# A change to a kernel

A Trainium2 kernel in raw Bass. Each change is traced through the code before it is run; then its result is given, and at the end why.

## The inputs

From the reference program:

~~~python
kernel_name = 'mk_conv_preact_d2_conv_nchw16_c7ac28'
_drawn_inputs = setup_inputs
def setup_inputs(seed: int = 0):
    np.random.seed(seed)
    _w = jnp.asarray
    def _rec_inputs():
        import jax
        import jax.numpy as jnp
        _gk = jax.random.key(seed)
        x = -0.000125 + 0.9999 * jax.random.normal(jax.random.fold_in(_gk, 1), (8, 16, 512, 512), jnp.float32)
        return x
    x = _rec_inputs()
    def _L0_conv_setup():
        import jax, jax.numpy as jnp
        import numpy as np
        from jax import lax
        K = 3
        P = 1
        _CONV_PAD = K - 1 - P
        def _rconv(a, w):
            return lax.conv_general_dilated(a, w, window_strides=(1, 1), padding=[(_CONV_PAD, _CONV_PAD), (_CONV_PAD, _CONV_PAD)], dimension_numbers=('NCHW', 'OIHW', 'NCHW'))
        key = jax.random.key(seed)
        k1, k2, k3, k4, k5 = jax.random.split(key, 5)
        N, C_IN, C_OUT, H, W = (8, 16, 16, 512, 512)
        x = jax.random.normal(k1, (N, C_IN, H, W), dtype=jnp.float32)
        scale = 1.0 / np.sqrt(C_IN * K * K)
        w_real = jax.random.normal(k2, (C_IN, C_OUT, K, K), dtype=jnp.float32) * scale
        w_imag = jax.random.normal(k3, (C_IN, C_OUT, K, K), dtype=jnp.float32) * scale
        b_real = jax.random.normal(k4, (C_OUT,), dtype=jnp.float32) * scale
        b_imag = jax.random.normal(k5, (C_OUT,), dtype=jnp.float32) * scale
        return {'x': x, 'w_real': w_real, 'w_imag': w_imag, 'b_real': b_real, 'b_imag': b_imag}
    _L0_conv_all = _L0_conv_setup()
    _L0_conv_in = {k: v for k, v in _L0_conv_all.items() if k in ('w_real', 'w_imag', 'b_real', 'b_imag', )}
    del _L0_conv_all
    def _L1_conv_setup():
        import jax, jax.numpy as jnp
        import numpy as np
        from jax import lax
        KERNEL_SIZE = 15
        def _mean_filter(x, k):
            B, C, H, W = x.shape
            pad = k // 2
            kh = jnp.ones((1, 1, k, 1), x.dtype) / k
            kw = jnp.ones((1, 1, 1, k), x.dtype) / k
            xr = x.reshape(B * C, 1, H, W)
            y = lax.conv_general_dilated(xr, kh, (1, 1), [(pad, pad), (0, 0)])
            y = lax.conv_general_dilated(y, kw, (1, 1), [(0, 0), (pad, pad)])
            return y.reshape(B, C, H, W)
        key = jax.random.key(seed)
        x = jax.random.normal(key, (8, 16, 512, 512), dtype=jnp.float32)
        return {'x': x}
    _L1_conv_all = _L1_conv_setup()
    _L1_conv_in = {k: v for k, v in _L1_conv_all.items() if k in ()}
    del _L1_conv_all
    return {
        "x": x,
        "L0_conv_w_real": _L0_conv_in["w_real"],
        "L0_conv_w_imag": _L0_conv_in["w_imag"],
        "L0_conv_b_real": _L0_conv_in["b_real"],
        "L0_conv_b_imag": _L0_conv_in["b_imag"],
    }
def setup_inputs(seed=0):
    import zlib
    import numpy as np
    out = dict(_drawn_inputs(seed))
    spreads = {}
    factors = {'L0_conv_b_real': 200.0, 'L0_conv_b_imag': 200.0}
    for name, (base, spread) in spreads.items():
        noise = np.random.default_rng([zlib.crc32(name.encode()), seed]).standard_normal(out[name].shape)
        drawn = base * np.exp(spread * noise) if base else spread * noise
        out[name] = jnp.asarray(drawn.astype(out[name].dtype))
    for name, factor in factors.items():
        out[name] = (out[name] * factor).astype(out[name].dtype)
    return out
~~~

## The kernel

This version passes the check below. Parts that the changes do not touch are left out, as marked.

~~~python
import itertools
from contextlib import ExitStack
import numpy as np
import concourse.bass as bass
from concourse import mybir
F32 = mybir.dt.float32
F16 = mybir.dt.float16
ALU = mybir.AluOpType
ACT = mybir.ActivationFunctionType
P = 128
B, C, H, W = 8, 16, 512, 512
HB = P // C
HL = HB // 2
HP = P // 2
T = H // HB
GROUP = 2 * HB
HALF = W // 2
NZ = 5
HZ = HALF + 8
K = 15
R = K // 2
EPS = 1e-5
CHUNK = 4
# ... lines 24 to 30 stand in the diff
BOX_SCALE = 16.0
PRIMED = 1
ROW_SCALE = 32.0
MAT_SCALE = 2048.0
TAB_SCALE = 65536.0
NS = 3
USES = [len(range(s, T // 2, NS)) for s in range(NS)]
NU = 3 * C
NV = P
# ... lines 40 to 42 left out
GROUP_T = 4
REC = 12 * HP + P
WRAP_SCALE = 4096.0
LOWER = [("base", 0), ("base", 1), ("cosine", 0), ("cosine", 1), ("cosine", 2),
         ("base", 2), ("wrap", 3), ("sine", 0), ("sine", 1), ("sine", 2)]
UPPER = [("base", 0), ("base", 1), ("sine", 0), ("sine", 1), ("sine", 2),
# ... lines 49 to 56 stand in the diff
    hb, c = p // HP * HL + p % HL, p % HP // HL
    h = (hb[:, None] * T + np.arange(T)[None, :])
    eye = np.eye(P)
    prev = np.zeros((P, P))
    nxt = np.zeros((P, P))
    for m in range(P):
        prev[(hb == hb[m] - 1) & (c == c[m]), m] = 1
        nxt[(hb == hb[m] + 1) & (c == c[m]), m] = 1
    def kern(n):
        n = np.asarray(n)
        odd = n % 2 == 1
        return np.where(odd, 2.0 / W / np.tan(np.pi * np.where(odd, n, 1) / W), 0.0)
# ... lines 69 to 99 left out
    trig = np.stack([np.cos(th * h), np.sin(th * h)], 1)
    virt = np.stack([np.ones_like(h) / H, np.cos(th * h) / H, np.sin(th * h) / H, 0.0 * h], 2)
    box = np.abs(np.arange(BAND)[None, :] - R - np.arange(P)[:, None]) <= R
    out = {
        "ident": eye, "prev": prev, "next_": nxt,
        "group_mean": (c[:, None] // 2 == c[None, :] // 2) / GROUP,
        "hilbert16": split(hil * TAB_SCALE)[..., 0:HALF], "hilbert32": hil,
        "cosw": np.broadcast_to(np.cos(th * wsep), (P, *wsep.shape)),
        "to_virtual": tov, "from_virtual": fromv,
        "ident16": eye, "band16": box,
        "stack_virtual": stackv.reshape(NV, P), "wrap_h16": wrap.reshape(T, P, P),
# ... lines 111 to 116 stand in the diff
        "trig_h": trig, "virt_h": virt,
        "hilbert_kernel": np.tile(kern(np.arange(W)), (P, 1)),
    }
    return {k: np.ascontiguousarray(v, dtype=np.float16 if k.endswith("16") else np.float32)
            for k, v in out.items()}
def build(nc, x, w_real, w_imag, b_real, b_imag, tab, bd_dram, out):
    x_v = x.rearrange("b c (s hl t) w -> b s c hl (t w)", s=2, hl=HL)
    out_v = out.rearrange("b c (s hl t) w -> b s c hl (t w)", s=2, hl=HL)
    with ExitStack() as ctx:
        def sb(name, shape, dt=F32):
            return ctx.enter_context(nc.sbuf_tensor(name, shape, dt))
        def sem(name):
            return ctx.enter_context(nc.semaphore(name))
        img = sb("img", [P, T, W])
        tb = {n: sb(n, list(tab[n].shape), tab[n].dtype) for n in TABLES if n not in IN_DRAM}
        vmat = sb("vmat", [NV, 12, NV], F16)
        cosw, sinw = tb["cosw"][:, :, QUARTER:], tb["cosw"][:, :, 0:HALF]
        arena = sb("arena", [P, 16 * W])
        piece = [arena[:, i * W:(i + 1) * W] for i in range(16)]
        gp_flat = [piece[1 + s].bitcast(F16) for s in range(NG)]
        gp = [piece[1 + s].bitcast(F16).rearrange("p (l j) -> p l j", l=2) for s in range(NG)]
# ... lines 138 to 147 stand in the diff
        q_row = [ob[2][:, s, :].rearrange("p (a j) -> p a j", a=2) for s in range(2)]
        stage = [ob_all[:, 0:3 * W].bitcast(F16), ob_all[:, 3 * W:6 * W].bitcast(F16),
                 arena[:, 12 * W:15 * W].bitcast(F16)]
        STAGED = 12 * HP
        GROUPS = T // GROUP_T
        BY_VECTOR = [g for g in range(GROUPS) if g % 4 == 3]
        STORES = [len(range(s, GROUPS, len(stage))) for s in range(len(stage))]
        assert GROUP_T * STAGED <= 6 * W
        vbase, vrow, vterm = q_row[0], q_row[1], term_row[0]
        hv = [sb(f"hv{l}", [NV, 2, HZ], F16) for l in range(2)]
        bd_all = sb("bd_all", [P, RB, REC], F16)
# ... lines 159 to 166 stand in the diff
        g32 = [piece[0], g32_more[:]]
        xT_more = sb("xT_more", [P, W])
        xT = [row.bitcast(F16).rearrange("p (k m) -> p k m", k=8) for row in (piece[9], xT_more[:])]
        wrap_row = sb("wrap_row", [P, W], F16)
        wrap_high = sb("wrap_high", [P, W], F16)
        block_mat = sb("block_mat", [P, 9, P])
        kappa = sb("kappa", [P, 3, T, 2])
        bias_c = sb("bias_c", [P, 2, T, 2])
        known = sb("known", [P, T, 2])
        half_row = sb("half_row", [P, NG, 2])
# ... lines 177 to 184 stand in the diff
        sc = sb("sc", [P, 28])
        h_odd = ctx.enter_context(nc.psum_tensor("h_odd", [P, W], F32))
        h_ps = ctx.enter_context(nc.psum_tensor("h_ps", [P, 2, W], F32))
        p0_own = [ctx.enter_context(nc.psum_tensor(f"p0_{i}", [P, W], F32)) for i in range(3)]
        p0 = [p0_own[0][:], h_ps[:, 1], p0_own[1][:], p0_own[2][:]]
        p1 = ctx.enter_context(nc.psum_tensor("p1", [P, W], F32))
        p2 = ctx.enter_context(nc.psum_tensor("p2", [P, W], F32))
        uv_ps, c_ps = p0[2], p0[3]
# ... lines 193 to 199 stand in the diff
        loaded = [sem(f"loaded{k}") for k in range(NCH - LAG // CHUNK)]
        loaded_pair = [sem(f"loaded_pair{q}") for q in range(LAG // 2)]
        uvw_ready, uv_summed, rows_counted = sem("uvw_ready"), sem("uv_summed"), sem("rows_counted")
        chain = sem("chain")
        s_mean, s_gmean, s_dev, s_gvar = sem("s_mean"), sem("s_gmean"), sem("s_dev"), sem("s_gvar")
        s_var, s_sd, s_scale, s_vsum, s_vscale = (sem("s_var"), sem("s_sd"), sem("s_scale"),
# ... lines 206 to 226 left out
        p1_ready, p2_ready, p0_ready = sem("p1_ready"), sem("p2_ready"), sem("p0_ready")
        t1_done, t2_done, first_added, q_done, x1_done = (sem("t1_done"), sem("t2_done"), sem("first_added"), sem("q_done"),
                                                      sem("x1_done"))
        x1_counted, half_made, x1_whole, stat_fixed = (sem("x1_counted"), sem("half_made"), sem("x1_whole"),
                                                       sem("stat_fixed"))
        bias_in, bias_added = sem("bias_in"), sem("bias_added")
        base_ready, pool_matrices = sem("base_ready"), sem("pool_matrices")
# ... lines 234 to 243 stand in the diff
        raw = [flat[:, i * 144:(i + 1) * 144].rearrange("p (o a b) -> p o a b", o=C, a=3) for i in range(2)]
        vraw = [flat[:, (2 + i) * 144:(3 + i) * 144].rearrange("p (o a b) -> p o a b", o=C, a=3)
                for i in range(2)]
        aa = flat[:, 576:864].rearrange("p (r f o b) -> p r f o b", r=2, f=3, o=C)
        base = flat[:, 864:1152].rearrange("p (f j o) -> p f j o", f=3, j=6)
        spaced = flat[:, 1152:1152 + 6 * NU].rearrange("p (j m) -> p j m", j=6)
        spaced16 = flat[:, 1440:1440 + 6 * NU].bitcast(F16).rearrange("p (j m) -> p j m", j=12)
        def room(ap, at):
            return ap[:, at:at + T * C].rearrange("p (t o) -> p t o", o=C)
        scratch, scratch_g = room(flat, 2048), room(flat, 4096)
        full = [room(flat, 2048 + T * C), room(ob_all, 0)]
# ... lines 255 to 258 left out
        def wait_rows(engine, b, t):
            if t >= T - LAG:
                engine.wait_ge(loaded_pair[(t - (T - LAG)) // 2], b * 32 + 32)
            elif t % CHUNK == 0:
                engine.wait_ge(loaded[t // CHUNK], b * 32 + 32)
# ... lines 264 to 278 left out
        def _(sp):
            sp.wait_ge(zeroed, 1)
            for i, wr in enumerate((w_real, w_imag)):
                w_flat = wr.rearrange("i o a b -> i (o a b)")
                for k in range(2):
                    sp.dma_start(flat[k * HP:(k + 1) * HP, i * 144:(i + 1) * 144],
                                 w_flat.unsqueeze(1).broadcast_to([C, HL, 144])).then_inc(w_in, 16)
                for k in range(3):
                    sp.dma_start(flat[32 * k:32 * k + C, (2 + i) * 144:(3 + i) * 144], w_flat).then_inc(w_in, 16)
            for i, br in enumerate((b_real, b_imag)):
                sp.dma_start(sc[0:HP:HL, 20 + i:21 + i], br.rearrange("(c o) -> c o", o=1)).then_inc(w_in, 16)
            for n in TABLES:
                if n not in IN_DRAM:
                    sp.dma_start(tb[n][:], tab[n]).then_inc(tab_in, 16)
            def load(b, k):
                for i in range(2):
                    sp.dma_start(img[i * HP:(i + 1) * HP, k * CHUNK:(k + 1) * CHUNK, :].rearrange("p t w -> p (t w)"),
                                 x_v[b, i, :, :, k * CHUNK * W:(k + 1) * CHUNK * W]).then_inc(loaded[k], 16)
            def load_pair(b, t):
                for i in range(2):
                    sp.dma_start(img[i * HP:(i + 1) * HP, t:t + 2, :].rearrange("p t w -> p (t w)"),
                                 x_v[b, i, :, :, t * W:(t + 2) * W]).then_inc(loaded_pair[(t - (T - LAG)) // 2], 16)
            def store(b, j, s):
                sp.wait_ge(row_out, PRIMED + b * T + j * 2 + 2)
                for i in range(2):
                    sp.dma_start(out_v[b, i, :, :, j * (2 * W):(j + 1) * (2 * W)],
                                 ob[s][i * HP:(i + 1) * HP].rearrange("p t w -> p (t w)")).then_inc(stored[s], 16)
# ... lines 306 to 309 left out
            sp.dma_start(bd_dram[:, :, STAGED:REC], tab["wrap_h16"]).then_inc(wrap_stored, 16)
            sp.wait_ge(matrices_made, 2)
            for t in range(T - LAG + CHUNK, T - CHUNK, 2):
                load_pair(0, t)
            sp.wait_ge(vmat_spaced, 1)
            for at in (0, HP):
                for k in range(3):
                    sp.dma_start(vmat[at + k * C:at + (k + 1) * C, :, at:at + NU],
                                 spaced16[32 * k:32 * k + C, :, :]).then_inc(vmat_in, 16)
            for g in range(GROUPS):
                if g == 2:
                    sp.wait_ge(vmat_in, 96)
                    sp.wait_ge(setup_done, 1)
                    for t in range(T - LAG, T - LAG + CHUNK, 2):
                        load_pair(0, t)
                if g in BY_VECTOR:
                    sp.wait_ge(bd_made, BY_VECTOR.index(g) + 1)
                else:
                    sp.wait_ge(bd_made_act, g + 1 - len([v for v in BY_VECTOR if v < g]))
# ... lines 329 to 331 left out
            for s in range(len(stage)):
                sp.wait_ge(bd_stored[s], 16 * STORES[s])
            sp.wait_ge(wrap_stored, 16)
            sp.dma_start(tail, tab["hilbert_kernel"]).then_inc(bias_in, 16)
            def matrices(b):
                def fetch(t, s):
                    sp.dma_start(bd_all[:, s], bd_dram[t]).then_inc(bd_in[s], 16)
                def turn(t, s, first):
                    sp.wait_ge(g_split, b * T + t + (PRIMED + 1))
                    sp.sem_inc(split_seen, 1)
                    if first * NG + s >= 2:
                        sp.wait_ge(h_made, b * T + t + (PRIMED - 1))
                        sp.sem_inc(slot_seen, 1)
                    for i in range(2):
                        sp.dma_start_transpose(xT[s % 2][:, :, (1 - i) * HP:(2 - i) * HP],
                                               gp_flat[s][i * HP:(i + 1) * HP]).then_inc(xt_in[s % 2], 16)
                sp.wait_ge(uv_summed, PRIMED + (b + 1) * NCH)
                for t in range(RB):
                    fetch(t, t)
                for t in range(NG):
                    turn(t, t, 0)
                    if t > RB:
                        sp.wait_ge(p0_ready, b * T + (PRIMED + t - RB))
                        fetch(t - 1, (t - 1) % RB)
                with sp.Fori(1, T // NG) as i:
                    for s in range(NG):
                        turn(i * NG + s, s, 1)
                        sp.wait_ge(p0_ready, b * T + i * NG + (PRIMED + s - RB))
# ... lines 360 to 378 stand in the diff
        def _(pe):
            mm = nc.tensor.matmul
            pe.wait_ge(tab_in, 16 * len(tb))
            def group_mean(n):
                pe.wait_ge(s_mean, n)
                mm(c_ps[:, 16:17], tb["group_mean"][:], sc[:, 0:1], start=True, stop=True).then_inc(s_gmean, 1)
            def group_variance(n):
                pe.wait_ge(s_dev, n)
                mm(c_ps[:, 17:18], tb["group_mean"][:], sc[:, 3:4], start=True, stop=True).then_inc(s_gvar, 1)
            def virtual_scales(b):
                pe.wait_ge(s_scale, b * 2 + 1)
                mm(c_ps[0:NV, 18:20], tb["to_virtual"][:], sc[:, 8:10], start=True, stop=True).then_inc(s_vsum, 1)
# ... lines 391 to 419 left out
            def edge_terms(mat, rows):
                def add(c0, c1, j, z, first, last):
# ... lines 422 to 433 left out
            def sum_part(b, q, part):
                k, r = q * 2 // CHUNK, q * 2 % CHUNK
                if part == 0:
                    wait_rows(pe, b, 2 * q)
                    if r == 0:
                        pe.wait_ge(uvw_ready, b * NCH + k + 1)
                cols = slice(part * HALF, (part + 1) * HALF)
# ... lines 441 to 451 left out
            def front_hilbert(b, i, s, first):
                n = b * T + i * NG + s
                pe.wait_ge(xt_in[s % 2], 32 * (b * (T // 2) + i * (NG // 2) + s // 2 + 1))
                if first * NG + s >= 1:
                    pe.wait_ge(h_split, PRIMED + n - 1)
                hilbert(lambda a: hrow_ps[s % 2][:, a * HALF:(a + 1) * HALF], xT[s % 2], HALF).then_inc(h_made, 1)
            def layer0(b):
# ... lines 459 to 474 left out
                mm(p0[2], tb["stack_virtual"][:], vrow[0:NV, :, :], start=True, stop=True).then_inc(v_stacked, 1)
# ... lines 476 to 478 left out
                def operands(s):
                    def half_terms(bank, j, i3, half, opens, closes):
                        lm, lp = ((0, 0), (0, 1), (1, 0))[i3]
                        rows = slice(half * HP, (half + 1) * HP)
# ... lines 483 to 497 left out
                def late_base(s, steps):
                    half_terms, wrap_terms = operands(s)
                    for i3 in steps:
                        if i3 < 3:
                            half_terms(p0[s % RB], 0, i3, 1, False, False)
                        else:
                            wrap_terms(1, True).then_inc(p0_ready, 1)
                def mix(i, s, first):
# ... lines 506 to 538 left out
                    pe.wait_ge(h_split, PRIMED + n + 1)
                    if first * NG + s >= RB:
                        pe.wait_ge(x1_done, PRIMED + n - (RB - 1))
# ... lines 542 to 544 left out
                    for r in range(10):
                        if r == min(LOWER.index(("cosine", 0)), UPPER.index(("sine", 0))):
                            pe.wait_ge(t1_done, PRIMED + n)
                            pe.wait_ge(t2_done, PRIMED + n)
# ... lines 549 to 575 left out
                for s in range(NG):
                    front(T // NG - 1, s, T // NG - 1)
                    mix(T // NG - 1, s, T // NG - 1)
                pe.wait_ge(p0_half, (b + 1) * T)
                pe.sem_inc(mix_step, 1)
                late_base(NG - 1, range(4))
# ... lines 582 to 628 stand in the diff
                if follow:
                    sum_part(b + 1, (T - LAG) // 2 - 1, 1)
                    for k in range((T - LAG) // CHUNK, NCH):
                        sum_rows(b + 1, k)
                    input_statistics(b + 1)
            for k in range(NCH):
                if k == NCH - SCRATCH // CHUNK:
# ... lines 636 to 645 left out
        def _(act):
            def copy(out_, in_):
                return nc.scalar.activation(out_, in_, ACT.Identity)
# ... lines 649 to 651 left out
            act.wait_ge(tab_in, 16 * len(tb))
            for k, (engine, j) in enumerate(CASTS):
                nth = len([e for e, _ in CASTS[:k] if e == engine])
                act.wait_ge(sums_made if engine == "vector" else sums_made_pool, nth + 1)
                copy(smat[:, :, j], (full if engine == "vector" else full_g)[nth % 2]).then_inc(casted, 1)
            act.wait_ge(casted, len(CASTS))
            act.wait_ge(matrices_made, 2)
            for g in range(GROUPS):
# ... lines 660 to 664 left out
                rows = smat[:, g * GROUP_T:(g + 1) * GROUP_T].rearrange("p t j o -> p (t j o)")
# ... lines 666 to 669 left out
            def virtual_input(b):
                act.wait_ge(uv_summed, PRIMED + (b + 1) * NCH)
                nc.scalar.activation(halves(uv32), parity(uv_ps[:]), ACT.Identity).then_inc(uv_kept, 1)
                act.wait_ge(vxt_made, b + 1)
                copy(uvT, uvT_ps).then_inc(vxt_kept, 1)
            act.wait_ge(bd_made, len(BY_VECTOR))
            act.wait_ge(bd_made_act, GROUPS - len(BY_VECTOR))
            def image(b, follow):
                virtual_input(b)
                deviation(b * 2 + 1)
                act.wait_ge(s_scale, b * 2 + 1)
                act.wait_ge(row_out, PRIMED + b * T)
                def normalise(i, s, first=1):
                    n = b * T + i * NG + s
                    if first > 0:
                        act.wait_ge(p0_ready, PRIMED + n - (NG - 1))
                    row = parity(img[:, i * NG + s, :])
                    if first * NG + s > 0:
                        act.wait_ge(g_split, PRIMED + n - 1)
                    nc.scalar.activation(halves(gp[s][:, 0, :]), row, ACT.Identity, bias=sc[:, 9:10], scale=sc[:, 8:9])
                    nc.scalar.activation(halves(g32[s % 2]), row, ACT.Identity,
                                         bias=sc[:, 9:10], scale=sc[:, 8:9]).then_inc(g_done, 1)
                def keep_hilbert(n, s, first=1):
                    act.wait_ge(h_made, PRIMED + n + 1)
                    if first * NG + s >= RB:
                        act.wait_ge(p0_ready, PRIMED + n - (RB - 1))
# ... lines 696 to 705 left out
                def add_half_row(n, t, s):
                    act.wait_ge(half_made, n + 1)
                    act.sem_inc(half_seen, 1)
                    for a in range(2):
                        row = img[:, t, a:W:2]
                        ins = nc.scalar.activation(row, row, ACT.Identity, bias=half_row[:, s, a:a + 1])
                    ins.then_inc(x1_whole, 1)
                def virtual_base():
                    act.wait_ge(v_mixed, b + 1)
                    act.wait_ge(edge_kept, b + 1)
                    for a in range(2):
                        ins = nc.scalar.activation(vbase[0:NV, a, :], p0[0][0:NV, a * HALF:(a + 1) * HALF], ACT.Identity,
                                                   bias=edge[0:NV, 6 + a:7 + a], scale=unscale[0:NV])
# ... lines 719 to 734 left out
                nc.scalar.activation(wrap_high[:], p0[2], ACT.Identity, scale=sc[:, 27:28]).then_inc(v_high, 1)
# ... lines 736 to 755 left out
                    if t + 1 < T:
                        half_mean(b * T + t + 1, t + 1, (t + 1) % NG, T // NG - 1)
                deviation(b * 2 + 2)
                act.wait_ge(s_scale, b * 2 + 2)
                def scaled(out_, in_, scale, bias=None):
# ... lines 761 to 792 stand in the diff
                            load_next(k * CHUNK, CHUNK, loaded[k])
                        if u >= T - R and u % 2 == 1:
                            load_next(u - R - 2, 2, loaded_pair[(u - (T - R)) // 2])
                            if u >= T - R + 2:
                                load_next(u - 3, 2, loaded_pair[(u - (T - R)) // 2 + 3])
                if follow:
                    load_next(T - 2, 2, loaded_pair[LAG // 2 - 1])
                    act.wait_ge(banded, (b + 1) * T)
            with act.Fori(0, B - 1) as b:
                image(b, True)
            image(B - 1, False)
        @block.vector
        def _(dve):
# ... lines 806 to 811 left out
            dve.sem_inc(uv_summed, PRIMED)
# ... lines 813 to 818 left out
            dve.wait_ge(tab_in, 16 * len(tb))
# ... lines 820 to 863 left out
            for blk, krow, col, swap, sr, si in ((0, 0, 1, False, 1, 1), (0, 0, 2, True, 1, -1),
                                                 (1, 2, 0, False, 1, 1), (2, 2, 0, True, -1, 1)):
                rows = slice(32 * blk, 32 * blk + C)
# ... lines 867 to 869 left out
            V.tensor_tensor(spaced16[:, 6:12], spaced, spaced16[:, 0:6], ALU.subtract).then_inc(vmat_spaced, 1)
            def spread_rows(g):
                if g >= len(stage):
                    dve.wait_ge(bd_stored[g % 3], 16 * (g // 3))
                rows = slice(g * GROUP_T, (g + 1) * GROUP_T)
# ... lines 875 to 887 left out
            for primed in (t1_done, t2_done, first_added, q_done, x1_done, g_split, h_made, h_split, p0_ready,
                           row_out, *stored):
                dve.sem_inc(primed, PRIMED)
            def count_row(b, t):
                if t % 2 == 0:
                    wait_rows(dve, b, t)
                V.bn_stats(stat[:, t, :], img[:, t, :]).then_inc(rows_counted, 1)
# ... lines 895 to 900 left out
            def statistics(n, b, of_input):
# ... lines 902 to 911 left out
                V.scalar_tensor_tensor(sc[:, 3:4], sc[:, 2:3], sc[:, 2:3], sc[:, 1:2],
                                       ALU.mult, ALU.add).then_inc(s_dev, 1)
                dve.wait_ge(s_gvar, n)
                V.tensor_scalar(sc[:, 4:5], c_ps[:, 17:18], EPS, None, ALU.add).then_inc(s_var, 1)
# ... lines 916 to 934 left out
            def scales(b, i):
# ... lines 936 to 966 left out
                V.tensor_tensor(hv[1][:, :, HALF:HALF + 4:3], vedge[:], hv[0][:, :, HALF:HALF + 4:3],
                                ALU.subtract).then_inc(vz_split, 1)
            def layer0(b):
# ... lines 970 to 975 left out
                V.tensor_tensor(img[:, 0, 0:1], img[:, 0, 0:1], bcol[:, 0:1], ALU.add).then_inc(bias_added, 1)
                dve.wait_ge(bias_added, 2 * b + 1)
                dve.wait_ge(bias_in, 16 * b + 16)
                V.scalar_tensor_tensor(img[:, 0, :], tail[:], bcol[:, 1:2], img[:, 0, :],
                                       ALU.mult, ALU.add).then_inc(bias_added, 1)
# ... lines 981 to 992 left out
                V.tensor_tensor(vrow[0:NV], vbase[0:NV], t1[0:NV], ALU.add).then_inc(v_rows, 1)
                def low_hilbert(n, s):
                    dve.wait_ge(h_kept, n + 1)
                    V.scalar_tensor_tensor(hp[s % RB][:, 1], halves(hrow_ps[s % 2]), 1.0 / TAB_SCALE, hp[s % RB][:, 0],
                                           ALU.mult, ALU.subtract).then_inc(h_split, 1)
# ... lines 998 to 1001 left out
                V.scalar_tensor_tensor(known[:, 0, 0:1], bcol[:, 0:1], 1.0 / HALF, known[:, 0, 0:1],
                                       ALU.mult, ALU.add).then_inc(c_kept, 1)
                dve.wait_ge(v_high, b + 1)
                V.scalar_tensor_tensor(wrap_row[:], p0[2], sc[:, 26:27], wrap_high[:],
                                       ALU.mult, ALU.subtract).then_inc(v_wrap, 1)
# ... lines 1007 to 1024 left out
                def wave_terms(n, t, s, first):
                    t1, t2 = term_row[s % 2]
                    if first * NG + s > 1:
                        dve.wait_ge(q_done, PRIMED + n - 1)
# ... lines 1029 to 1040 left out
                def finish_row(n, t, s, first):
                    dve.wait_ge(q_done, PRIMED + n + 1)
                    dve.wait_ge(p0_ready, PRIMED + n + 1)
                    V.scalar_tensor_tensor(parity(img[:, t, :]), halves(p0[s % RB]), unscale, q_row[s % 2],
                                           ALU.mult, ALU.add).then_inc(x1_done, 1)
                    dve.wait_ge(x1_done, PRIMED + n + 1)
                    V.bn_stats(stat[:, t, :], img[:, t, :]).then_inc(x1_counted, 1)
# ... lines 1048 to 1056 left out
                def sum_head(t):
                    dve.wait_ge(x1_whole, b * T + t + 1)
                    if t == 1:
                        ins = V.tensor_tensor(head, img[:, 0, :], img[:, 1, :], ALU.add)
                    else:
                        dve.wait_ge(head_chain, b * (R - 1) + t - 1)
                        ins = V.tensor_tensor(head, head, img[:, t, :], ALU.add)
                    ins.then_inc(head_chain if t < R else presummed, 1)
# ... lines 1065 to 1081 left out
                    finish_row(b * T + t, t, t % NG, T // NG)
                dve.wait_ge(half_made, (b + 1) * T)
                V.scalar_tensor_tensor(parity_mean, parity_mean, 0.5, known[:], ALU.mult, ALU.add).then_inc(stat_fixed, 1)
                dve.wait_ge(stat_fixed, b + 1)
                statistics(b * 2 + 2, b, False)
            def layer1(b, follow):
# ... lines 1088 to 1101 stand in the diff
                        dve.wait_ge(stored[j % NS], PRIMED + 32 * (b * USES[j % NS] + j // NS))
                    dve.wait_ge(banded, b * T + u + 1)
                    V.scalar_tensor_tensor(ob[j % NS][:, u % 2, :], p0[0], 1.0 / (K * K * BOX_SCALE), img[:, u, :],
                                           ALU.mult, ALU.add).then_inc(row_out, 1)
# ... lines 1106 to 1121 stand in the diff
                            counted[0] = t + 1
                add_box(T - 1)
                if follow:
                    for t in range(counted[0], T):
                        count_row(b + 1, t)
            scales(0, 0)
            assert links[0] == FIRST_LINKS, links[0]
            with dve.Fori(0, B - 1) as b:
# ... lines 1130 to 1136 left out
        def _(pool):
            G = nc.gpsimd
            pool.wait_ge(max_w, 1)
            G.partition_all_reduce(sc[:, 1:2], sc[:, 0:1], P, bass.bass_isa.ReduceOp.max).then_inc(max_all, 1)
            pool.wait_ge(tab_in, 16 * len(tb))
            def sum_weights(b, k):
                pool.wait_ge(uv_summed, PRIMED + b * NCH + max(k - 1, 0))
                rows = tb["virt_h"][:, k * CHUNK:(k + 1) * CHUNK, :].rearrange("p t j -> p (t j)")
# ... lines 1145 to 1156 left out
            for n, j in enumerate(range(4, 6)):
                row_sum(G, link, scratch_g, full_g[n % 2], j).then_inc(sums_made_pool, 1)
# ... lines 1159 to 1163 left out
            def layer0(b):
                def split_g(n, s):
                    pool.wait_ge(g_done, n + 1)
                    G.tensor_tensor(gp[s][:, 1, :], g32[s % 2], gp[s][:, 0, :], ALU.subtract).then_inc(g_split, 1)
                def add_terms(n, t, s, first):
                    q = q_row[s % 2]
                    if first * NG + s > 1:
                        pool.wait_ge(x1_done, PRIMED + n - 1)
                    pool.wait_ge(t1_done, PRIMED + n + 1)
                    G.tensor_tensor(q, term_row[s % 2][0], parity(img[:, t, :]), ALU.add).then_inc(first_added, 1)
                    pool.wait_ge(first_added, PRIMED + n + 1)
                    pool.wait_ge(t2_done, PRIMED + n + 1)
                    G.tensor_tensor(q, q, term_row[s % 2][1], ALU.add).then_inc(q_done, 1)
                def presum(n, t):
                    at_r, rows = t - (T - R), R - 1
                    pool.wait_ge(x1_whole, n + 1)
# ... lines 1180 to 1183 left out
                    else:
                        pool.wait_ge(tail_chain, b * (rows - 1) + at_r - 1)
                        ins = G.tensor_tensor(tail, tail, img[:, t, :], ALU.add)
                    ins.then_inc(tail_chain if at_r < rows else presummed, 1)
# ... lines 1188 to 1204 left out
                        slot(i, s, 1)
                for t in range(T - NG, T):
                    slot(t // NG, t % NG, t // NG, sum_t=t - 5 if t - 5 >= T - R else None)
                add_terms(b * T + T - 1, T - 1, (T - 1) % NG, T // NG)
                for t in range(T - 5, T):
# ... lines 1210 to 1226 stand in the diff
            pool.wait_ge(setup_done, 1)
            with pool.Fori(0, B - 1) as b:
                layer0(b)
                layer1(b, True)
            layer0(B - 1)
            layer1(B - 1, False)
_INS = ["x", "L0_conv_w_real", "L0_conv_w_imag", "L0_conv_b_real", "L0_conv_b_imag"]
def kernel(**inputs):
# ... lines 1235 to 1242 left out
    tab = {}
    for name, a in tables().items():
        arrays[f"tab_{name}"] = a
        tab[name] = nc.dram_tensor(f"tab_{name}", a.shape, mybir.dt.from_np(a.dtype), kind="ExternalInput").ap()
# ... lines 1247 to 1251 left out
~~~

## The check

Each version is built for the chip and then run in the instruction-level simulator with its race detector on. The run must end, and the outputs must be finite and agree with the reference within bounds. A version can fail by a data race, a semaphore race, a deadlock, NaN or inf, wrong values, a read of memory that it has not written, or a refusal by the build. The simulator fills memory that was never written with NaN and refuses most reads of bytes that still belong to an earlier tile. The race detector takes semaphore waits and drains, with what follows from them, as order. Queue order serves between TensorE's matmuls and transposes, except in the row-tile case below; on another engine it does not order a compute instruction's write after an earlier compute instruction's read, whatever the distance. It also counts as data races, when nothing orders them, two engines on one PSUM bank and 32-partition quadrant, reads included; two matmuls from different row tiles of one tiling mode into one bank and quadrant; and two Pool instructions in which different Q7 cores both read or both write the same 16 partitions, the cores being counted from each operand's start partition. A wait on an engine's compute instruction covers its earlier compute instructions. Most reads of SBUF or PSUM bytes last written under another tensor's name are refused, padding included.

## Change 1, to the kernel above

~~~diff
--- before.py
+++ after.py
@@ -24,7 +24,9 @@
 NCH = T // CHUNK
 CASTS = [("vector", 0), ("gpsimd", 4), ("vector", 1), ("gpsimd", 5), ("vector", 2), ("vector", 3)]
 SCRATCH = 16
-NDIFF = T - K
+NDIFF = T - 1
+NTURN = 4
+COPIES = 5
 LAG = 16
 NQ = W // P
 BAND = P + 2 * R
@@ -49,8 +51,8 @@
          ("base", 2), ("cosine", 0), ("cosine", 1), ("cosine", 2), ("wrap", 3)]
 TABLES = ["ident", "prev", "next_", "group_mean", "cosw",
           "to_virtual", "from_virtual", "stack_virtual", "low_rows", "c_mask", "trig_h", "trig_swapped", "virt_h",
-          "hilbert_kernel", "hl_mask", "hilbert32", "wrap_h16", "ident16", "hl_mask16", "hb_mask16", "band16", "hilbert16"]
-IN_DRAM = ("hilbert_kernel", "wrap_h16")
+          "hilbert_kernel", "hl_mask", "ends", "no_row", "hilbert32", "wrap_h16", "ident16", "hl_mask16", "hb_mask16", "band16", "hilbert16"]
+IN_DRAM = ("hilbert_kernel", "wrap_h16", "no_row")
 def tables():
     th = 2 * np.pi / W
     p = np.arange(P)
@@ -111,6 +113,7 @@
         "low_rows": np.repeat([low for _, low, _ in kinds], C)[:, None],
         "trig_swapped": np.roll(trig, HP, 0),
         "hl_mask16": (p % HL)[:, None] == np.arange(HL)[None, :],
+        "ends": np.stack([hb == 0, -1.0 * (hb == HB - 1)], 1), "no_row": np.zeros((C, R * W)),
         "hl_mask": (p % HL)[:, None] == np.arange(HL)[None, :],
         "hb_mask16": hb[:, None] == hb[None, :],
         "c_mask": c[:, None] == np.arange(C)[None, :],
@@ -138,10 +141,13 @@
         uv32, uvT = piece[7], piece[8].rearrange("p (k m) -> p k m", k=4)
         hp = [piece[10 + s].bitcast(F16).rearrange("p (l a n) -> p l a n", l=2, a=2) for s in range(RB)]
         smat = arena[:, 0:12 * W].bitcast(F16).rearrange("p (t j o) -> p t j o", t=T, j=12)
-        diff = [piece[s] for s in range(2)]
-        parts = [piece[2 + s].bitcast(F16).rearrange("p (l k m) -> p l k m", l=2, k=NQ) for s in range(2)]
+        diff = [piece[s] for s in (0, 1, 11)]
+        parts = [piece[s].bitcast(F16).rearrange("p (l k m) -> p l k m", l=2, k=NQ) for s in (2, 3, 12)]
         head, tail = piece[14], piece[15]
-        kept_row = [piece[4 + r] for r in range(R - 1)] + [head]
+        across = [piece[4 + r] for r in range(R)]
+        across_all = arena[:, 4 * W:(4 + R) * W]
+        def diff_row(u):
+            return across[u - 1] if u <= R else diff[u % 3] if u < T - R else across[u - (T - R)]
         ob_all = sb("ob_all", [P, NS * 2 * W])
         ob = [ob_all[:, s * 2 * W:(s + 1) * 2 * W].rearrange("p (r w) -> p r w", r=2) for s in range(NS)]
         term_row = [[ob[s][:, i, :].rearrange("p (a j) -> p a j", a=2) for i in range(2)] for s in range(2)]
@@ -159,8 +165,6 @@
         bd = [bd_all[:, s, 0:STAGED].rearrange("p (j m) -> p j m", j=12) for s in range(RB)]
         wrap_mat = [bd_all[:, s, STAGED:REC] for s in range(RB)]
         flat_bd = bd_all[:].rearrange("p s r -> p (s r)").bitcast(F32)
-        turn_mat = {n: flat_bd[:, i * P:(i + 1) * P]
-                    for i, n in enumerate(("ident", "neg_ident", "neg_prev", "next_"))}
         uvw = [flat_bd[:, W + i * 16 * C:W + (i + 1) * 16 * C].rearrange("p (j c) -> p j c", j=16)
                for i in range(2)]
         g32_more = sb("g32_more", [P, W])
@@ -177,8 +181,7 @@
         vmean = sb("vmean", [NV, 2])
         vedge = sb("vedge", [NV, 2, 2])
         vwrap = sb("vwrap", [P, 3, 2])
-        mean_in = sb("mean_in", [P, C])
-        mean_row = sb("mean_row", [P, C])
+        edge_bias = sb("edge_bias", [P, 2])
         edge = sb("edge", [P, 8])
         stat = sb("stat", [P, T, 6])
         parity_mean = stat[:, :, 1:6:3]
@@ -193,7 +196,8 @@
         hrow_ps = [h_ps[:, 0], h_odd[:]]
         uvT_ps = h_odd[:].rearrange("p (k m) -> p k m", k=4)
         c_tab = h_ps[:, 1, 0:3 * P].rearrange("p (i t a) -> p i t a", i=3, a=2)
-        turned_ps = [h_ps[:, s, :].rearrange("p (k m) -> p k m", k=NQ) for s in range(2)]
+        turned_ps = [bank.rearrange("p (k m) -> p k m", k=NQ)
+                     for bank in (h_ps[:, 0, :], h_ps[:, 1, :], h_odd[:], p1[:])]
         tab_in, w_in, zeroed = sem("tab_in"), sem("w_in"), sem("zeroed")
         setup_chain, setup_done = sem("setup_chain"), sem("setup_done")
         vmat_spaced, vmat_in = sem("vmat_spaced"), sem("vmat_in")
@@ -234,10 +238,9 @@
         max_w, max_all = sem("max_w"), sem("max_all")
         moved, presummed, head_ready, tail_ready = sem("moved"), sem("presummed"), sem("head_ready"), sem("tail_ready")
         head_chain, tail_chain = sem("head_chain"), sem("tail_chain")
-        mats_ready, mean_made, mean_spread = sem("mats_ready"), sem("mean_made"), sem("mean_spread")
-        mean_kept, bordered = sem("mean_kept"), sem("bordered")
+        ends_ready, scaled_row = sem("ends_ready"), sem("scaled_row")
+        before_in, after_in = [sem(f"before_in{s}") for s in range(2)], sem("after_in")
         turned, high_done, low_done, banded = sem("turned"), sem("high_done"), sem("low_done"), sem("banded")
-        row_kept = sem("row_kept")
         row_out, stores_held, half_seen = sem("row_out"), sem("stores_held"), sem("half_seen")
         stored = [sem(f"stored{s}") for s in range(NS)]
         flat = img[:, T - SCRATCH:T, :].rearrange("p t w -> p (t w)")
@@ -360,19 +363,45 @@
                         fetch(i * NG + s - 1, (s - 1) % RB)
                 sp.wait_ge(p0_ready, (b + 1) * T + (PRIMED - RB))
                 fetch(T - 1, (T - 1) % RB)
+            def rows_before(b):
+                def shifted(first, rows, signal):
+                    to, at = across_all[:, first * W:(first + rows) * W], T - R + first
+                    of = img[:, at:at + rows, :].rearrange("p t w -> p (t w)")
+                    for hl in range(HL - 1):
+                        sp.dma_start(to[hl + 1:P:HL], of[hl:P:HL]).then_inc(signal, 16)
+                    sp.dma_start(to[HP:P:HL], of[HL - 1:HP:HL]).then_inc(signal, 16)
+                sp.wait_ge(p0_ready, (b + 1) * T + PRIMED)
+                sp.dma_start(across_all[0:HP:HL], tab["no_row"]).then_inc(before_in[0], 16)
+                sp.wait_ge(x1_whole, (b + 1) * T - 3)
+                shifted(0, 4, before_in[0])
+                sp.wait_ge(x1_whole, (b + 1) * T)
+                shifted(4, 3, before_in[1])
+            def rows_after(b):
+                of = img[:, 0:R, :].rearrange("p t w -> p (t w)")
+                sp.wait_ge(turned, b * T + R + 1)
+                for hl in range(HL - 1):
+                    sp.dma_start(across_all[hl:P:HL], of[hl + 1:P:HL]).then_inc(after_in, 16)
+                sp.dma_start(across_all[HL - 1:HP:HL], of[HP:P:HL]).then_inc(after_in, 16)
+                sp.dma_start(across_all[HP + HL - 1:P:HL], tab["no_row"]).then_inc(after_in, 16)
             with sp.Fori(0, B - 1) as b:
                 matrices(b)
+                rows_before(b)
                 for j in range(T // 2):
                     if j == T // 2 - 2:
                         sp.wait_ge(loaded_pair[LAG // 2 - 1], b * 32 + 64)
                         sp.sem_inc(stores_held, 1)
                     store(b, j, j % NS)
+                    if j == 2:
+                        rows_after(b)
                     if j == 4:
                         sp.wait_ge(turned, b * T + 1)
                         sp.dma_start(tail, tab["hilbert_kernel"]).then_inc(bias_in, 16)
             matrices(B - 1)
+            rows_before(B - 1)
             for j in range(T // 2):
                 store(B - 1, j, j % NS)
+                if j == 2:
+                    rows_after(B - 1)
             for s in range(NS):
                 sp.wait_ge(stored[s], PRIMED + 32 * B * USES[s])
         @block.tensor
@@ -582,47 +611,38 @@
                 group_mean(b * 2 + 2)
                 group_variance(b * 2 + 2)
             def layer1(b, follow):
-                def turn_row(u, *terms):
+                def turn_first():
                     for k in range(NQ):
-                        for i, (mat, row) in enumerate(terms):
-                            m = mm(turned_ps[u % 2][:, k, :], row[:, k * P:(k + 1) * P], mat,
-                                   start=(i == 0), stop=(i == len(terms) - 1))
+                        cols = slice(k * P, (k + 1) * P)
+                        mm(turned_ps[0][:, k, :], head[:, cols], tb["ident"][:], start=True, stop=False)
+                        m = mm(turned_ps[0][:, k, :], tail[:, cols], tb["prev"][:], start=False, stop=True)
                     m.then_inc(turned, 1)
                 def turn_step(u):
-                    if u >= 2:
-                        pe.wait_ge(low_done, b * T + u - 1)
-                    if u <= R:
-                        turn_row(u, (turn_mat["ident"], img[:, u + R, :]),
-                                 (turn_mat["neg_prev"], img[:, u + T - R - 1, :]))
-                    elif u < T - R:
-                        pe.wait_ge(moved, b * NDIFF + u - R)
-                        turn_row(u, (turn_mat["ident"], diff[u % 2]))
-                    else:
-                        pe.wait_ge(row_kept, b * R + u - (T - R) + 1)
-                        turn_row(u, (turn_mat["next_"], kept_row[u - (T - R)]),
-                                 (turn_mat["neg_ident"], img[:, u - R - 1, :]))
+                    if u >= NTURN:
+                        pe.wait_ge(low_done, b * T + u - (NTURN - 1))
+                    pe.wait_ge(scaled_row, b * NDIFF + u)
+                    for k in range(NQ):
+                        m = nc.tensor.transpose(turned_ps[u % NTURN][:, k, :], diff_row(u)[:, k * P:(k + 1) * P],
+                                                tb["ident"][:])
+                    m.then_inc(turned, 1)
                 def box_row(u):
                     pe.wait_ge(low_done, b * T + u + 1)
                     pe.wait_ge(row_out, PRIMED + b * T + u)
                     for k in range(NQ):
                         lo, hi = max(k * P - R, 0), min(k * P + P + R, W)
                         for l in range(2):
-                            m = mm(p0[0][:, lo:hi], parts[u % 2][:, l, k, :],
+                            m = mm(p0[0][:, lo:hi], parts[u % 3][:, l, k, :],
                                    tb["band16"][:, lo - k * P + R:hi - k * P + R],
                                    start=(u == 0 and k == 0 and l == 0),
                                    stop=(u == T - 1 and k == NQ - 1 and l == 1), skip_group_check=True)
                     m.then_inc(banded, 1)
                 pe.wait_ge(head_ready, b + 1)
                 pe.wait_ge(tail_ready, b + 1)
-                turn_row(0, (tb["ident"][:], head[:]), (tb["prev"][:], tail[:]))
-                pe.wait_ge(mean_made, b + 1)
-                mm(c_ps[:, 24:24 + C], sc[:, 24:25].broadcast_to([P, P]), mean_in[:], start=True, stop=True).then_inc(mean_spread, 1)
-                pe.wait_ge(mats_ready, b * 4 + 2)
+                turn_first()
+                turn_step(1)
                 for u in range(T):
-                    if u + 1 < T:
-                        if u + 1 == T - R:
-                            pe.wait_ge(mats_ready, b * 4 + 4)
-                        turn_step(u + 1)
+                    if u + 2 < T:
+                        turn_step(u + 2)
                     box_row(u)
                     if follow and u > LAG:
                         sum_part(b + 1, (u - LAG - 1) // 2, (u - LAG - 1) % 2)
@@ -761,32 +781,34 @@
                     if bias is None:
                         return nc.scalar.activation(out_, in_, ACT.Identity, scale=scale)
                     return nc.scalar.activation(out_, in_, ACT.Identity, bias=bias, scale=scale)
+                def scale_row(u):
+                    act.wait_ge(moved, b * NDIFF + u)
+                    bias = edge_bias[:, 0:1] if u <= R else edge_bias[:, 1:2] if u >= T - R else None
+                    scaled(diff_row(u), diff_row(u), sc[:, 10:11], bias).then_inc(scaled_row, 1)
                 def high_part(u):
-                    if R < u < T - R or u == 0:
-                        act.wait_ge(turned, b * T + u + 1)
-                    else:
-                        act.wait_ge(bordered, b * (2 * R) + (u if u <= R else u - (T - R) + R + 1))
-                    if u >= 2:
-                        act.wait_ge(banded, b * T + u - 1)
-                    copy(parts[u % 2][:, 0], turned_ps[u % 2]).then_inc(high_done, 1)
+                    act.wait_ge(turned, b * T + u + 1)
+                    if u >= 3:
+                        act.wait_ge(banded, b * T + u - 2)
+                    copy(parts[u % 3][:, 0], turned_ps[u % NTURN]).then_inc(high_done, 1)
                 act.wait_ge(presummed, b * 2 + 2)
                 scaled(head, head, sc[:, 10:11], sc[:, 18:19]).then_inc(head_ready, 1)
-                scaled(turn_mat["ident"], tb["ident"][:], sc[:, 10:11]).then_inc(mats_ready, 1)
-                scaled(turn_mat["neg_prev"], tb["prev"][:], sc[:, 17:18]).then_inc(mats_ready, 1)
+                act.wait_ge(ends_ready, b + 1)
+                scale_row(1)
+                scale_row(2)
                 high_part(0)
-                scaled(turn_mat["next_"], tb["next_"][:], sc[:, 10:11]).then_inc(mats_ready, 1)
-                scaled(turn_mat["neg_ident"], tb["ident"][:], sc[:, 17:18]).then_inc(mats_ready, 1)
                 def load_next(t, rows, signal):
                     act.wait_ge(row_out, PRIMED + b * T + t + rows)
-                    if t + rows <= NDIFF:
-                        act.wait_ge(moved, b * NDIFF + t + rows)
+                    if t + rows + R <= NDIFF:
+                        act.wait_ge(moved, b * NDIFF + t + rows + R)
+                    if t < R:
+                        act.wait_ge(after_in, (b + 1) * (16 * COPIES))
                     for i in range(2):
                         act.dma_start(img[i * HP:(i + 1) * HP, t:t + rows, :].rearrange("p t w -> p (t w)"),
                                       x_v[b + 1, i, :, :, t * W:(t + rows) * W]).then_inc(signal, 16)
                 for u in range(1, T):
+                    if u + 2 < T:
+                        scale_row(u + 2)
                     high_part(u)
-                    if u <= R:
-                        copy(kept_row[u - 1], img[:, u - 1, :]).then_inc(row_kept, 1)
                     if follow:
                         k = u // CHUNK - 2
                         if u % CHUNK == CHUNK - 1 and 0 <= k < NCH - LAG // CHUNK:
@@ -1088,14 +1110,8 @@
                 counted = [0]
                 def low_part(u):
                     dve.wait_ge(high_done, b * T + u + 1)
-                    V.tensor_tensor(parts[u % 2][:, 1], turned_ps[u % 2], parts[u % 2][:, 0],
+                    V.tensor_tensor(parts[u % 3][:, 1], turned_ps[u % NTURN], parts[u % 3][:, 0],
                                     ALU.subtract).then_inc(low_done, 1)
-                def border(u):
-                    dve.wait_ge(turned, b * T + u + 1)
-                    first, op = (0, ALU.add) if u <= R else (HP + HL - 1, ALU.subtract)
-                    edge_cols = turned_ps[u % 2][:, :, first:first + HP - HL + 1:HL]
-                    V.tensor_tensor(edge_cols, edge_cols, mean_row[:].unsqueeze(1).broadcast_to([P, NQ, C]),
-                                    op).then_inc(bordered, 1)
                 def add_box(u):
                     j = u // 2
                     if u % 2 == 0:
@@ -1106,16 +1122,13 @@
                 dve.wait_ge(presummed, b * 2 + 2)
                 dve.wait_ge(s_scale, b * 2 + 2)
                 V.tensor_scalar(tail, tail, sc[:, 10:11], sc[:, 23:24], ALU.mult, ALU.add).then_inc(tail_ready, 1)
-                V.tensor_scalar(mean_in[:], tb["c_mask"][:], sc[:, 14:15], None, ALU.mult).then_inc(mean_made, 1)
-                dve.wait_ge(mean_spread, b + 1)
-                V.tensor_copy(mean_row[:], c_ps[:, 24:24 + C]).then_inc(mean_kept, 1)
-                dve.wait_ge(mean_kept, b + 1)
-                for u in range(T):
-                    low_part(u)
-                    if u >= 1:
-                        add_box(u - 1)
-                    if u + 1 <= R or T - R <= u + 1 < T:
-                        border(u + 1)
+                V.tensor_scalar(edge_bias[:], tb["ends"][:], sc[:, 14:15], None, ALU.mult).then_inc(ends_ready, 1)
+                low_part(0)
+                low_part(1)
+                for u in range(1, T):
+                    add_box(u - 1)
+                    if u + 1 < T:
+                        low_part(u + 1)
                     if follow and u >= LAG:
                         for t in range(counted[0], u - LAG + 1 + min(max(u - (T - R - 1), 0), 4)):
                             count_row(b + 1, t)
@@ -1210,17 +1223,25 @@
                     presum(b * T + t, t)
             def layer1(b, follow):
                 def difference(u):
-                    if u >= R + 3:
-                        pool.wait_ge(turned, b * T + u - 1)
-                    G.tensor_tensor(diff[u % 2], img[:, u + R, :], img[:, u - R - 1, :],
-                                    ALU.subtract).then_inc(moved, 1)
-                pool.wait_ge(s_scale, b * 2 + 2)
-                for u in range(R + 1, T - R):
+                    if u <= R:
+                        pool.wait_ge(before_in[0], (b + 1) * 80)
+                        if u > 4:
+                            pool.wait_ge(before_in[1], (b + 1) * 64)
+                        more, less = img[:, u + R, :], diff_row(u)
+                    elif u < T - R:
+                        if u > R + 3:
+                            pool.wait_ge(turned, b * T + u - 2)
+                        more, less = img[:, u + R, :], img[:, u - R - 1, :]
+                    else:
+                        pool.wait_ge(after_in, (b + 1) * (16 * COPIES))
+                        more, less = diff_row(u), img[:, u - R - 1, :]
+                    G.tensor_tensor(diff_row(u), more, less, ALU.subtract).then_inc(moved, 1)
+                for u in range(1, T):
                     difference(u)
                     if follow and u >= LAG - 1 and (u - (LAG - 1)) % CHUNK == 0:
                         sum_weights(b + 1, (u - (LAG - 1)) // CHUNK)
                 if follow:
-                    for k in range((T - R - LAG) // CHUNK + 1, NCH):
+                    for k in range((T - LAG) // CHUNK + 1, NCH):
                         sum_weights(b + 1, k)
             for k in range(NCH):
                 sum_weights(0, k)
~~~

### Trace

1. Hunks in order.
   - Constants: NDIFF = 63, NTURN = 4, COPIES = 5.
   - Tables: `ends` [128,2] goes to SBUF, `no_row` [16,3584] stays in DRAM.
   - Arena: `diff` is pieces 0, 1, 11; `parts` 2, 3, 12; `across` 4 to 10. `turn_mat`, `mean_in` and `mean_row` go, `edge_bias` comes.
   - PSUM: `turned_ps` gets four banks: h_ps 0, h_ps 1, h_odd, p1.
   - Semaphores: six removed; `ends_ready`, `scaled_row`, `before_in[2]`, `after_in` added.
   - SP: `rows_before`, `rows_after`.
   - PE: transposes of `diff_row(u)`, two rows ahead.
   - ACT: `scale_row`, new waits in `high_part` and `load_next`.
   - DVE: `edge_bias`, no border, reordered loop.
   - Pool: differences for u = 1..63; the `s_scale` wait is removed.

2. Shapes. With T = 64, R = 7, HL = 4, `across_all[0:HP:HL]` is 16 partitions by 3584, as `no_row` is. `to[hl+1:P:HL]` from `of[hl:P:HL]` is 32 partitions each for hl = 0..2. `to[HP:P:HL]` (64..124) from `of[HL-1:HP:HL]` (3..63) is 16 each. Partition = half*64 + c*4 + hl, so these copy block hb-1 into hb, and hb 0 gets zeros. `rows_after` mirrors it, with zeros at 67, 71..127 (hb 7). All 128 partitions are written, and the partition step sits in dim 0, as the Trainium skill's SBUF page demands.

3. Counts. `before_in[0]` gets 1 + 4 DMAs = 80, `before_in[1]` 4 = 64, `after_in` 3 + 1 + 1 = 5, so 80. The waits are `(b + 1) * 80`, `* 64` and `* (16 * COPIES)`. Each asks for the full total, as the DMA page requires. The next image's increments follow p0_ready or turned of that image, which follow the waits.

4. Do the DMAs into pieces 4 to 10 meet layer 0's users? gp[3], uv32, uvT, xT and hp live around there. SP waits `p0_ready, (b + 1) * T + PRIMED`, the last late_base of the image. PE's reads are then done, and PE had waited for the transposing DMAs (`xt_in`) and for `h_split`. That closes it, for diff pieces 0, 1, 11 too, since Pool waits on before_in first.

5. Are the copied img rows final? `shifted(0, 4)` takes rows 57..60 after x1_whole counts 61 rows; `shifted(4, 3)` takes 61..63 after 64. `difference(u)` for u <= 4 uses across 0..3 under before_in[0], and u = 5..7 adds before_in[1]. Pool's reads img[8] to img[63] follow those same waits, so the lost `s_scale` wait leaves no row unguarded.

6. Values. u = 1: img[8] minus the previous block's row 57, the old img[u+T-R-1]. Interior: img[u+7] - img[u-8]. u = 57: next block's row 0 minus img[49], as before. Then `sc[:, 10:11]` scales. At hb 0 the leaving row is zero, so the shift must be added; at hb 7 subtracted: `ends` holds +1 and -1. The old border added `mean_row` at columns 0, 4..60 and subtracted it at 67..127, the same blocks. `mean_row` was a sum of sc14 over a channel times sc24. Whether that equals sc14 rests on an unprinted sc24, with 1/8 the natural value for eight blocks.

7. edge_bias: DVE writes it, then `ends_ready`; ACT waits `b + 1` before scale_row(1). Its rewrite next image follows DVE's wait on high_done of row 63, which on ACT comes after scale_row(63). `ends` is loaded with the other SBUF tables under tab_in.

8. diff ring of three. Pool at u = 11 waits turned b*T + 9: row 8 turned, the same slot (8 % 3 = 11 % 3). Rows 8, 9, 10 need no ring wait. ACT scales in place after moved, PE transposes after `scaled_row, b * NDIFF + u`. scale_row runs for 1, 2 and then 3..63, 63 in all.

9. PSUM ring. Row 4 takes bank h_ps 0 after low_done b*T + 1, which is low_part(0); low follows high, so both readers are finished. Rows 2 and 3 open h_odd and p1: layer 0's readers on ACT and DVE precede head_ready and tail_ready, both waited by PE. At the end box_row(63) waits low_done b*T + 64 before PE goes to the next image's banks. The fp32 transposes write fp32, a legal PSUM output; readers use a different bank from the one PE writes.

10. parts ring of three: high_part(3) waits banded b*T + 1, box_row(0), the last reader of slot 0. In general u - 2 covers row u - 3. The next image's gp writes follow ACT's wait on `banded, (b + 1) * T`.

11. Are across rows overwritten too early by `rows_after`? SP waits turned b*T + 8: row 7 is transposed, so all seven rows have been consumed. Row 57 onward waits after_in, then reads.

12. load_next. Chunk t = 0 at u = 11 waits moved 11 (row 3's last difference is u = 11) and after_in. t = 4 waits moved 15 and after_in. Pair 48 waits moved 57; pair 54, moved 63. For rows 56 and up no moved wait remains, but row_out >= 58 implies differences past 56, the last that reads row 63. rows_before's DMA reads lie before moved.

13. Can it stall? ACT at u = 11 waits after_in: SP needs row_out of row 5 and turned 8. ACT has already issued high_part(11), and PE and DVE need nothing more. add_box(6) needs store 0, issued before store 2 and rows_after.
    First trips: box(0) needs low 0; add_box(0) follows low 1, whose turn precedes the loop. Middle: PE turn(u+2) needs low_done of u-2 and scaled u+2; Pool's difference u+2 needs row u-1 turned. Indices only fall around the circle.

14. Pool's sum_weights. k comes at u = 15 + 4k and waits for chunk k-2, whose last sum_part is at PE u = 4k + 12. The next difference, 16 + 4k, is wanted first at PE u = 14 + 4k, later than that. The loop ends at k = 12 (u = 63), and the tail starts at (64-16)//4 + 1 = 13: none missing, none doubled. The line incrementing uv_summed is unprinted.

15. Last trips: turn reaches 63 in PE u = 61, low 63 in DVE u = 62, and add_box(63) follows. ACT at u = 63 waits row_out 62, which DVE reaches without ACT's further help. DVE's count of row 48 at u = 60 uses the pair loaded at ACT u = 57.

16. Weighing. No fault is found. The riskiest new access is the DMA overwrite of across and its img source; `sp.wait_ge(turned, b * T + R + 1)` and the `after_in` wait in load_next close it. What remains is unprinted: sc24 and the uv_summed increment. The forecast is a pass.

Verdict before the run: it passes the check (chance of passing: 83 in 100).

### Result

The version passed the check. It also gave the right result on a Trainium2 chip.

## Why change 1 passed

A near version failed with a semaphore race:

~~~text
SemaphoreRace: Pool (I-13800) waits for semaphore $215 before_in >= 80, which can be met by SP (I-432) (incremented it to 16), SP (I-434) (incremented it to 32), SP (I-435) (incremented it to 48), SP (I-436) (incremented it to 64), SP (I-437) (incremented it to 80) and also by SP (I-437) (incremented it to 80), SP (I-439) (incremented it to 96), SP (I-440) (incremented it to 112), SP (I-441) (incremented it to 128), SP (I-442) (incremented it to 144): on hardware the wait may pass after either.
~~~

From that version to this one (the hunks that bear on the fault; one other is left out):

~~~diff
--- before.py
+++ after.py
@@ -240,5 +240,5 @@
         head_chain, tail_chain = sem("head_chain"), sem("tail_chain")
         ends_ready, scaled_row = sem("ends_ready"), sem("scaled_row")
-        before_in, after_in = sem("before_in"), sem("after_in")
+        before_in, after_in = [sem(f"before_in{s}") for s in range(2)], sem("after_in")
         turned, high_done, low_done, banded = sem("turned"), sem("high_done"), sem("low_done"), sem("banded")
         row_out, stores_held, half_seen = sem("row_out"), sem("stores_held"), sem("half_seen")
@@ -365,16 +365,16 @@
                 fetch(T - 1, (T - 1) % RB)
             def rows_before(b):
-                def shifted(first, rows):
+                def shifted(first, rows, signal):
                     to, at = across_all[:, first * W:(first + rows) * W], T - R + first
                     of = img[:, at:at + rows, :].rearrange("p t w -> p (t w)")
                     for hl in range(HL - 1):
-                        sp.dma_start(to[hl + 1:P:HL], of[hl:P:HL]).then_inc(before_in, 16)
-                    sp.dma_start(to[HP:P:HL], of[HL - 1:HP:HL]).then_inc(before_in, 16)
+                        sp.dma_start(to[hl + 1:P:HL], of[hl:P:HL]).then_inc(signal, 16)
+                    sp.dma_start(to[HP:P:HL], of[HL - 1:HP:HL]).then_inc(signal, 16)
                 sp.wait_ge(p0_ready, (b + 1) * T + PRIMED)
-                sp.dma_start(across_all[0:HP:HL], tab["no_row"]).then_inc(before_in, 16)
+                sp.dma_start(across_all[0:HP:HL], tab["no_row"]).then_inc(before_in[0], 16)
                 sp.wait_ge(x1_whole, (b + 1) * T - 3)
-                shifted(0, 4)
+                shifted(0, 4, before_in[0])
                 sp.wait_ge(x1_whole, (b + 1) * T)
-                shifted(4, 3)
+                shifted(4, 3, before_in[1])
             def rows_after(b):
                 of = img[:, 0:R, :].rearrange("p t w -> p (t w)")
@@ -1225,5 +1225,7 @@
                 def difference(u):
                     if u <= R:
-                        pool.wait_ge(before_in, b * 144 + (80 if u <= 4 else 144))
+                        pool.wait_ge(before_in[0], (b + 1) * 80)
+                        if u > 4:
+                            pool.wait_ge(before_in[1], (b + 1) * 64)
                         more, less = img[:, u + R, :], diff_row(u)
                     elif u < T - R:
~~~

The place where it could most easily have broken is the count on the shifted rows. `rows_before` issues nine DMAs per image: five before the last `x1_whole` wait (one `no_row`, four for rows 57 to 60) and four after it.

In the near version all nine raised one `before_in`, and Pool waited for `b * 144 + 80` and then `b * 144 + 144`. The message shows that a wait for 80 can be met by SP I-432 to I-437, but also by increments from I-437 and the later group I-439 to I-442. DMAs of the second group can fill the count while one of the first is still in flight, so Pool could read `across` rows not yet landed. The Trainium skill's DMA page states the rule: with DMAs sharing one semaphore, a threshold can be passed by a later DMA's early engine completions.

Here `shifted(0, 4, before_in[0])` and `shifted(4, 3, before_in[1])` split the groups. `pool.wait_ge(before_in[0], (b + 1) * 80)` and `pool.wait_ge(before_in[1], (b + 1) * 64)` each ask for everything issued so far, so no other increment can stand in. The next image's increments come only after SP's wait on `p0_ready` at `(b + 1) * T + PRIMED`, which lies behind Pool's work of the image before.

The trace in hindsight. Step 3 decided it: "Each asks for the full total", with 80 = 5 x 16 and 64 = 4 x 16.

Step 9 is right that "readers use a different bank from the one PE writes", though that is a result of a wait and not a reason in itself. A bank is reused every four rows, and what keeps the engines apart is PE's waits on `low_done`: `pe.wait_ge(low_done, b * T + u - (NTURN - 1))`, which the step itself quotes for row 4, and already before it the `pe.wait_ge(low_done, b * T + u + 1)` of `box_row`.

Step 5 credits the before_in waits for the lost `s_scale` wait. That holds: they follow `x1_whole`.

Step 6 rested on an unprinted sc24 and step 14 on an unprinted `uv_summed` line. The pass and the correct chip result settle both in effect: the values agree and no count is missing.

To carry over. When several DMAs raise one semaphore and a reader waits for part of the total, check whether later DMAs can be in flight before that wait is met without being ordered after the increments it counts; a separate semaphore per group, waited to its full total, removes the doubt.
